# A change to a kernel

A Trainium2 kernel in Tile. Each change is traced through the code before it is run; then its result is given, and at the end why.

## The inputs

From the reference program:

~~~python
kernel_name = 'mk_hybrid_d2_jaxref_r4_2a8d07'
~~~

The reference program's inputs, by name, type and shape:

~~~text
L0_attn_a_x: float32 [2, 2048, 256]
L0_attn_a_W_in: float32 [256, 512]
L0_attn_a_W_xproj: float32 [256, 128]
L0_attn_a_W_dt: float32 [64, 256]
L0_attn_a_b_dt: float32 [256]
L0_attn_a_W_out: float32 [256, 256]
L0_attn_a_b_out: float32 [256]
L0_attn_a_W_res: float32 [256, 32]
L0_attn_a_A_log: float32 [16]
L0_attn_b_attn_W: float32 [256, 512]
L0_attn_b_attn_b: float32 [512]
L0_attn_b_freq_W: float32 [512, 64]
L0_attn_b_freq_b: float32 [64]
L0_attn_b_out_W: float32 [128, 256]
L0_attn_b_out_b: float32 [256]
L0_attn_b_proj_W: float32 [256, 256]
L0_attn_b_proj_b: float32 [256]
L0_attn_b_identity: float32 [256]
L0_ffn_slot_init: float32 [64, 256]
L0_ffn_w1: float32 [512, 128]
L0_ffn_b1: float32 [128]
L0_ffn_w2: float32 [128, 64]
L0_ffn_b2: float32 [64]
L0_ffn_tau: float32 [1]
L0_ffn_Wih: float32 [768, 256]
L0_ffn_Whh: float32 [768, 256]
L0_ffn_bih: float32 [768]
L0_ffn_bhh: float32 [768]
L0_ffn_wq: float32 [256, 64]
L0_ffn_bq: float32 [64]
L0_ffn_wk: float32 [256, 64]
L0_ffn_bk: float32 [64]
L0_ffn_wv: float32 [256, 256]
L0_ffn_bv: float32 [256]
L0_ffn_ln_g: float32 [256]
L0_ffn_ln_b: float32 [256]
L0_ffn_wvp: float32 [256, 256]
L0_ffn_bvp: float32 [256]
L0_ffn_wo: float32 [256, 256]
L0_ffn_bo: float32 [256]
L1_attn_a_W_in: float32 [1024, 256]
L1_attn_a_conv_w: float32 [512, 4]
L1_attn_a_conv_b: float32 [512]
L1_attn_a_k_ssm: float32 [512, 1024]
L1_attn_a_D_skip: float32 [512]
L1_attn_a_W_out: float32 [256, 512]
L1_attn_b_Wq: float32 [256, 256]
L1_attn_b_Wk: float32 [256, 256]
L1_attn_b_Wv: float32 [256, 256]
L1_attn_b_Wo: float32 [256, 256]
L1_ffn_W1: float32 [1024, 256]
L1_ffn_b1: float32 [1024]
L1_ffn_W2: float32 [256, 1024]
L1_ffn_b2: float32 [256]
~~~

## The kernel

This version passes the check below. Parts that the changes do not touch are left out, as marked.

~~~python
import math
from contextlib import ExitStack
import concourse.bass as bass
import concourse.tile as tile
from concourse import mybir
from concourse.bass import ds
from concourse.masks import make_causal_mask, make_identity
from concourse._compat import with_exitstack
F32 = mybir.dt.float32
AF = mybir.ActivationFunctionType
ALU = mybir.AluOpType
AX = mybir.AxisListType
PSUM = bass.MemoryType.PSUM
DRAM = bass.MemoryType.DRAM
P = 128
B, S, D = 2, 2048, 256
NT = B * S
NI = NT // P
NB = S // P
CH = 512
NCH = NT // CH
LN_EPS = 1e-5
N = 16
TS = 16
SUBS = 4
CSCALE = 2.0**30
SMALL = 1e-10
MAG_EPS = 1e-8
LN10 = math.log(10.0)
LOG_EXP = "natural_log_exp_and_others"
MAGIC = 12582912.0
TWO_PI_HI = 6.28125
TWO_PI_LO = 2.0 * math.pi - TWO_PI_HI
PI_BELOW = 3.1415925
L_CONV = 1024
TOEP = L_CONV + P
KREV = 1280
MASKED = -1e30
BF16 = mybir.dt.bfloat16
HALF = P // 2
GROUPS = 32
TG = 16
F32R = mybir.dt.float32r
def new(pool, shape, name, **kw):
    return pool.tile(list(shape), F32, name=name, tag=name, **kw)
class Kernel:
    def __init__(self, tc, ins):
        self.tc, self.nc, self.a = tc, tc.nc, ins
    def constants(self, pool):
        nc = self.nc
        self.ident = new(pool, [P, P], "ident")
        make_identity(nc, self.ident)
        self.ones1 = new(pool, [1, P], "ones1")
        nc.vector.memset(self.ones1, 1.0)
    def load(self, pool, name, shape=None, pat=None, eng=None, **kw):
        ap = self.a[name]
        if pat is not None:
            ap = ap.rearrange(pat, **kw)
        t = new(pool, shape or ap.shape, "w_" + name)
        (eng or self.nc.sync).dma_start(out=t, in_=ap)
        return t
    def load_row(self, pool, name):
        return self.load(pool, name, pat="(o n) -> o n", o=1)
    def load_cols(self, pool, name):
        n = self.a[name].shape[0]
        p = min(n, P)
        t = new(pool, [p, n // p], "w_" + name)
        with self.nc.allow_non_contiguous_dma(reason="a short vector"):
            self.nc.sync.dma_start(out=t, in_=self.a[name].rearrange("(k p) -> p k", p=p))
        return t
    def load_bcast(self, pool, name, parts=P):
        n = self.a[name].shape[0]
        t = new(pool, [parts, n], "w_" + name)
        self.nc.sync.dma_start(
            out=t, in_=self.a[name].rearrange("(o n) -> o n", o=1).to_broadcast([parts, n])
        )
        return t
    def rsqrt(self, pool, out, v, name):
        nc = self.nc
        y = new(pool, v.shape, name + "_y")
        nc.scalar.activation(y, v, AF.Sqrt)
        nc.vector.reciprocal(y, y)
        w = new(pool, v.shape, name + "_w")
        nc.vector.tensor_tensor(w, v, y, ALU.mult)
        nc.vector.tensor_tensor(w, w, y, ALU.mult)
        nc.vector.tensor_scalar(w, w, -0.5, 1.5, ALU.mult, ALU.add)
        nc.vector.tensor_tensor(out, y, w, ALU.mult)
    def norm_transpose(self, pool, psum, src, tiles, xT, xtok=None, lo=None):
        nc = self.nc
        G = min(8, len(tiles))
        for g0 in range(0, len(tiles), G):
            group = tiles[g0 : g0 + G]
            xs = [src(i) for i in group]
            mv = new(pool, [P, G, 2], "ln_mv")
            for j, x in enumerate(xs):
                st = new(pool, [P, 6], "ln_st")
                nc.vector.bn_stats(st, x)
                nc.vector.bn_aggr(mv[:, j, :], st)
            ve = new(pool, [P, G], "ln_ve")
            nc.vector.tensor_scalar(ve, mv[:, :, 1], LN_EPS, None, ALU.add)
            rs = new(pool, [P, G], "ln_rs")
            self.rsqrt(pool, rs, ve, "ln")
            for j0 in range(0, G, 2):
                ps = new(psum, [P, 2, 2, P], "ps_tr")
                for j in (j0, j0 + 1):
                    if xtok is None:
                        xn = new(pool, [P, D], "ln_xn")
                    else:
                        xn = xtok[:, group[j], 0:D]
                    nc.vector.tensor_scalar(
                        xn, xs[j], mv[:, j, 0:1], rs[:, j : j + 1], ALU.subtract, ALU.mult
                    )
                    for k in range(2):
                        nc.tensor.transpose(ps[:, j - j0, k, :], xn[:, k * P : (k + 1) * P], self.ident)
                c0 = (g0 + j0) * P
                turned = lambda t: t[:, :, c0 : c0 + 2 * P].rearrange("p k (j t) -> p j k t", j=2)
                if lo is None:
                    nc.scalar.copy(turned(xT), ps)
                else:
                    self.split(pool, ps, turned(xT), turned(lo))
    def add_to_x(self, i, ps):
        self.nc.vector.tensor_tensor(self.x[:, i, :], self.x[:, i, :], ps, ALU.add)
    def scan_tables(self, zs, dtd, dxd, tabd):
        tc, nc = self.tc, self.nc
        with ExitStack() as c:
            wp = c.enter_context(tc.tile_pool(name="sa_w", bufs=1))
            tp = c.enter_context(tc.tile_pool(name="sa_t", bufs=2))
            lp = c.enter_context(tc.tile_pool(name="sa_ln", bufs=3))
            xp = c.enter_context(tc.tile_pool(name="sa_x", bufs=16))
            pp = c.enter_context(tc.tile_pool(name="sa_ps", bufs=4, space=PSUM))
            pt = c.enter_context(tc.tile_pool(name="sa_pt", bufs=2, space=PSUM))
# ... lines 132 to 136 left out
            hp = c.enter_context(tc.tile_pool(name="sa_h", bufs=2))
# ... lines 138 to 141 left out
            def src(i):
                t = new(xp, [P, D], "sa_xi")
                nc.sync.dma_start(out=t, in_=self.a["x"][i * P : (i + 1) * P, :])
                return t
# ... lines 146 to 197 left out
        nc.scalar.activation(e, ps, AF.Abs, bias=bias)
# ... lines 199 to 207 left out
        acc = new(pool, sh, "sp_a")
# ... lines 209 to 213 left out
    def scan(self, y, dtd, dxd, tabd):
        tc, nc = self.tc, self.nc
        V, A, G = nc.vector, nc.scalar, nc.gpsimd
        J, TURN = 64, TG * GROUPS
        with ExitStack() as c:
            cp = c.enter_context(tc.tile_pool(name="sc_c", bufs=1))
            wp = c.enter_context(tc.tile_pool(name="sc_w", bufs=2))
            yp = c.enter_context(tc.tile_pool(name="sc_y", bufs=2))
            pp = c.enter_context(tc.tile_pool(name="sc_ps", bufs=1, space=PSUM))
            py = c.enter_context(tc.tile_pool(name="sc_py", bufs=2, space=PSUM))
            pa = c.enter_context(tc.tile_pool(name="sc_pa", bufs=1, space=PSUM))
# ... lines 225 to 304 left out
            def load(t0, j):
                tc_, ng, dx, cs = tg[j]
                for d, t in ((dtd, ng), (dxd, dx)):
                    for b in range(B):
                        ap = d[:, ds(t0 + b * S, TG), :].rearrange("r t j -> r (t j)")
                        nc.sync.dma_start(
                            out=t[b * 64 : (b + 1) * 64].rearrange("p t j -> p (t j)"),
                            in_=ap.unsqueeze(0).to_broadcast([16, 4, TG * J]),
                        )
            def rows(t0, j):
                A.copy(tg[j][0], tabs[:, :, ds(t0, TG)])
            def picked(j, k2):
                V.tensor_tensor(
                    tg[j][3][:, k2], tg[j][0][:, 2 + k2, :].unsqueeze(2).to_broadcast([P, TG, 8]),
                    pick.rearrange("p b r -> p (b r)").unsqueeze(1).to_broadcast([P, TG, 8]), ALU.mult,
                )
            def decay(j, s0, n, what):
                ng = tg[j][1][:, s0 : s0 + n]
                if what == 0:
                    A.activation(ng, ng, AF.Exp, scale=aneg)
                else:
                    A.activation(ng, ng, AF.Identity, scale=0.125, bias=-0.125)
            def drive(j, k, k2, o):
                A.activation(
                    bx[o][:, k2], tg[j][2][:, k], AF.Identity, scale=tg[j][0][:, k2, k : k + 1],
                    bias=0.0 if k2 else SMALL,
                )
            hc, hd = new(pp, [P, 2], "hc"), new(pp, [P, 2], "hd")
            w = lambda sh, name: new(wp, [P, *sh], name)
            wa = lambda name: new(pa, [P, J], name)
            def step(k, g, before, act_gap, dve_gap):
                tc_, ng, dx, cs = tg[g]
                ng = ng[:, k]
# ... lines 338 to 410 left out
                V.scalar_tensor_tensor(kd[o], kc, 0.5, dl, ALU.mult, ALU.add)
            def project(g, k, yps):
                for k2 in range(2):
                    nc.tensor.matmul(
                        yps[:, k, :], hist[g][:, k, k2], tg[g][3][:, k2, k], start=k2 == 0, stop=k2 == 1
                    )
            def outputs(t0, yps):
                ys = new(yp, [J, B, 4, TG], "ys")
                V.tensor_copy(ys, yps.rearrange("p t (b r) -> p b r t", b=B))
                for r in range(4):
                    nc.sync.dma_start(
                        out=yv[(r % 2) * J : (r % 2 + 1) * J, r // 2, :, ds(t0, TG)], in_=ys[:, :, r]
                    )
# ... lines 424 to 431 left out
            with tc.For_i(0, S, TURN) as iv:
                A.preload_act_table_set(LOG_EXP)
                with tc.manual_schedule():
                    late = None
                    for g in range(GROUPS):
# ... lines 437 to 439 left out
                        def act_gap(k):
                            for k2 in range(2):
                                if k + 1 < TG:
                                    drive(j, k + 1, k2, (k + 1) % 2)
                                else:
                                    drive(nxt, 0, k2, 0)
                            if k == 1:
                                rows(iv + (g + 1) * TG, nxt)
                            if 3 <= k < 11:
                                decay(nxt, (k - 3) // 2 * 4, 4, (k - 3) % 2)
                        def dve_gap(k):
                            if k == 1 and late is not None:
                                outputs(*late)
                            if k in (3, 4):
                                picked(nxt, k - 3)
                        for k in range(TG):
                            def before():
                                if k:
                                    project(j, k - 1, yps)
                                elif late is not None:
                                    project(1 - j, TG - 1, late[1])
# ... lines 461 to 464 left out
    def sublayer_a(self):
        tc, nc = self.tc, self.nc
        with ExitStack() as c:
            dp = c.enter_context(tc.tile_pool(name="a_dram", bufs=1, space=DRAM))
            kp = c.enter_context(tc.tile_pool(name="a_keep", bufs=1))
            tabd = dp.tile([96, NT], F32, name="tabd", tag="tabd")
            dtd = dp.tile([4, NT + TG, 64], F32, name="dtd", tag="dtd")
            dxd = dp.tile([4, NT + TG, 64], F32, name="dxd", tag="dxd")
# ... lines 473 to 480 left out
            pp = c.enter_context(tc.tile_pool(name="a_ps", bufs=4, space=PSUM))
# ... lines 482 to 489 left out
    def open_x(self):
        self.x = new(self.xpool(), [P, NI, D], "x")
    def load_x(self, src):
        xv = src.rearrange("(i p) d -> p i d", p=P)
        for i in range(0, NI, 4):
            self.nc.sync.dma_start(out=self.x[:, i : i + 4, :], in_=xv[:, i : i + 4, :])
    def router_weights(self, pool):
        tc, nc = self.tc, self.nc
        V, A = nc.vector, nc.scalar
# ... lines 499 to 516 left out
        with tc.tile_pool(name="rw_t", bufs=1) as tp, tc.tile_pool(name="rw_ps", bufs=1, space=PSUM) as pp:
# ... lines 518 to 553 left out
    def router(self):
        tc, nc = self.tc, self.nc
        V, A = nc.vector, nc.scalar
        w = self.r
        with ExitStack() as c:
            kp = c.enter_context(tc.tile_pool(name="r_k", bufs=1))
            lp = c.enter_context(tc.tile_pool(name="r_ln", bufs=3))
            tp = c.enter_context(tc.tile_pool(name="r_t", bufs=2))
            pt = c.enter_context(tc.tile_pool(name="r_pt", bufs=2, space=PSUM))
            pp = c.enter_context(tc.tile_pool(name="r_ps", bufs=3, space=PSUM))
            pa = c.enter_context(tc.tile_pool(name="r_pa", bufs=1, space=PSUM))
# ... lines 565 to 619 left out
            for b in range(B):
                rows = slice(b * 64, (b + 1) * 64)
                for i in range(NB):
# ... lines 623 to 626 left out
                    self.add_to_x(b * NB + i, ps[:, :D])
    def transposed(self, pool, pt, t, name):
        ps = new(pt, [P, 2, P], "ps_tr")
        for k in range(2):
            self.nc.tensor.transpose(ps[:, k, :], t[:, k * P : (k + 1) * P], self.ident)
        out = new(pool, [P, 2, P], name)
        self.nc.vector.tensor_copy(out, ps)
        return out
    def slots(self, tp, pp, pt, si_ps):
        nc = self.nc
        V, A = nc.vector, nc.scalar
        w = self.r
        slot = w["slot"]
        def product(lhs, rhs, n, bias=None, n0=0):
            ps = new(pp, [P, CH], "ps")
            o = ps[:, :n]
            if bias is not None:
                nc.tensor.matmul(o, self.ones1, bias, start=True, stop=False)
            for k in range(2):
                nc.tensor.matmul(
                    o, lhs[:, k, :], rhs[:, k, n0 : n0 + n], start=bias is None and k == 0, stop=k == 1
                )
            return o
# ... lines 650 to 690 left out
        ps = new(pt, [P, P], "ps_tr")
# ... lines 692 to 716 left out
    def bias_rows(self, pool, row, name, n):
        nc = self.nc
        V = nc.vector
        t = pool.tile([P, n], BF16, name=name, tag=name)
# ... lines 721 to 723 left out
        for k in range(3):
            piece = pool.tile([1, n], BF16, name=f"{name}_{k}", tag=f"{name}_{k}")
# ... lines 726 to 730 left out
    def sublayer_b(self):
        tc, nc = self.tc, self.nc
        V, A, G = nc.vector, nc.scalar, nc.gpsimd
        TURN, H = 1.0 / (2.0 * math.pi), 64
        with ExitStack() as c:
            kp = c.enter_context(tc.tile_pool(name="b_k", bufs=1))
# ... lines 737 to 740 left out
            ones_b = kp.tile([P, P], BF16, name="b_ones", tag="b_ones")
# ... lines 742 to 757 left out
            def before_first(k):
                n = 2**k
                G.tensor_copy(ab[k % 2][:H, :, 0:n], front[:H, 1:2].unsqueeze(2).to_broadcast([H, B, n]))
            def put(k, b, t, w, ps, move):
                n = 2**k
                wa = min(w, S - n - t)
                if wa > 0:
                    move(0, ab[k % 2][:H, b, t + n : t + n + wa], ps[:H, :wa])
                move(1, ab[k % 2][H:, b, t : t + w], ps[H:, :w])
            with ExitStack() as c2:
                lp = c2.enter_context(tc.tile_pool(name="b_ln", bufs=3))
                xp = c2.enter_context(tc.tile_pool(name="b_x", bufs=1))
                pt = c2.enter_context(tc.tile_pool(name="b_pt", bufs=2, space=PSUM))
                pp = c2.enter_context(tc.tile_pool(name="b_ps", bufs=4, space=PSUM))
# ... lines 772 to 785 left out
                def product(out, lhsT, rhs):
                    for k in range(2):
                        nc.tensor.matmul(out, lhsT(k), rhs(k), start=k == 0, stop=k == 1)
                def turned(w):
                    t = new(xp, [P, 2, P], "b_wT", bufs=2)
                    ps = new(pt, [P, 2, 2, P], "ps_tr")
                    for k in range(2):
                        nc.tensor.transpose(ps[:, 0, k, :], w[:, k * P : (k + 1) * P], self.ident)
                    A.copy(t, ps[:, 0])
                    return t
# ... lines 796 to 817 left out
                    def move(half, out, in_):
                        rows = slice(half * H, (half + 1) * H)
                        if half:
                            V.tensor_scalar(out, in_, front[rows, 0:1], None, ALU.add)
                        else:
                            A.activation(out, in_, AF.Identity, bias=front[rows, 0:1])
# ... lines 824 to 832 left out
            tp = c.enter_context(tc.tile_pool(name="b_t", bufs=3))
            yp = c.enter_context(tc.tile_pool(name="b_y", bufs=12))
            pf = c.enter_context(tc.tile_pool(name="b_pf", bufs=2, space=PSUM))
            pz = c.enter_context(tc.tile_pool(name="b_pz", bufs=4, space=PSUM))
            px = c.enter_context(tc.tile_pool(name="b_px", bufs=2, space=PSUM))
            c.enter_context(tc.manual_schedule(engines={mybir.EngineType.PE}))
            def phases(k, t0, b):
                f = new(pf, [P, CH], "ps_f")
                nc.tensor.matmul(f, total, ab[k % 2][:, b, t0 : t0 + CH], start=True, stop=True)
                return self.sine(tp, f, fb)
            def level(k, t0, b, sc):
                last, out = k == LEVELS - 1, []
                wide = D if last else 3 * P
                for j0 in range(0, 4, 2):
                    mx, zs = new(tp, [P, 2], "b_mx"), []
                    for j in (j0, j0 + 1):
# ... lines 849 to 853 left out
                        V.tensor_reduce(
                            mx[:, j - j0 : j - j0 + 1], z[:, 0:D], AX.X, ALU.max, apply_absolute_value=True
                        )
                        zs.append((b * NB + t0 // P + j, z))
                    V.tensor_scalar(mx, mx, 1e-6, None, ALU.add)
                    V.reciprocal(mx, mx)
                    for j, (i, z) in enumerate(zs):
                        if last:
                            y = new(yp, [P, D], "b_y")
                            V.scalar_tensor_tensor(y, z[:, 0:D], mx[:, j : j + 1], v[:, i, :], ALU.mult, ALU.mult)
                        else:
                            y = new(yp, [P, P], "b_abt")
                            A.activation(y, z[:, D:], AF.Copy, scale=mx[:, j : j + 1])
                        out.append(y)
                return out
            def turn_ab(k, t0, b, ys):
                for j0 in range(0, 4, 2):
                    ps = new(px, [P, D], "ps_x")
                    for j in range(2):
                        nc.tensor.transpose(ps[:, j * P : (j + 1) * P], ys[j0 + j], self.ident)
                    put(
                        k + 1, b, t0 + j0 * P, 2 * P, ps,
                        lambda half, out, in_: A.copy(out, in_) if half else V.tensor_copy(out, in_),
                    )
            def turn_y(y):
                ps = new(px, [P, D], "ps_x")
                for k in range(2):
                    nc.tensor.transpose(ps[:, k * P : (k + 1) * P], y[:, k * P : (k + 1) * P], self.ident)
                yT = new(yp, [P, 2, P], "b_yT")
                A.copy(yT.rearrange("p k t -> p (k t)"), ps)
                return yT
            def project(i, yT):
                ps = new(px, [P, D], "ps_x")
                for k in range(2):
                    nc.tensor.matmul(ps, yT[:, k], pw[:, k], start=k == 0, stop=False)
                nc.tensor.matmul(ps, ones_b, pb, start=False, stop=True)
                self.add_to_x(i, ps)
            LEVELS = S.bit_length() - 1
            todo = [(k, t0, b) for k in range(LEVELS) for t0 in range(S - CH, -1, -CH) for b in range(B)]
            ahead = [phases(*todo[0]), phases(*todo[1])]
            done, ready = None, []
            def turns():
                for args in ready:
                    project(*args)
                del ready[:]
                if done is not None:
                    (k, t0, b), ys = done
                    if k < LEVELS - 1:
                        turn_ab(k, t0, b, ys)
                    else:
                        ready.extend((b * NB + t0 // P + j, turn_y(y)) for j, y in enumerate(ys))
            for g, what in enumerate(todo):
                if what[1:] == (S - CH, 0) and what[0] < LEVELS - 1:
                    before_first(what[0] + 1)
                if g + 2 < len(todo):
                    ahead.append(phases(*todo[g + 2]))
                ys = level(*what, ahead[g])
                turns()
                done = what, ys
            turns()
            done = None
            turns()
    def sine(self, pool, f, bias):
        nc = self.nc
        V, A = nc.vector, nc.scalar
        u = new(pool, [P, CH], "sn_u")
        A.activation(u, f, AF.Identity, bias=bias)
        k = new(pool, [P, CH], "sn_k")
        V.tensor_scalar(k, u, MAGIC, None, ALU.add)
        V.scalar_tensor_tensor(u, k, MAGIC, u, ALU.subtract, ALU.subtract)
        A.activation(u, u, AF.Sin, scale=-2.0 * PI_BELOW)
        return u
    def sublayer_c(self):
        tc, nc = self.tc, self.nc
        V, A, G = nc.vector, nc.scalar, nc.gpsimd
        E, TAPS = 4, L_CONV // P
        Q = P // 4
        W = L_CONV + P + P - Q
        with ExitStack() as c:
            dp = c.enter_context(tc.tile_pool(name="c_dram", bufs=1, space=DRAM))
            yd = dp.tile([E * P, NB, B, P], F32, name="c_yd", tag="c_yd")
            xd = dp.tile([E * P, NT], F32, name="c_xd", tag="c_xd")
            kp = c.enter_context(tc.tile_pool(name="c_k", bufs=1))
            xT = new(kp, [P, 2, NT], "c_xT")
            wi = self.load(kp, "C_W_inT", pat="(k p) n -> p k n", p=P)
            wo = self.load(kp, "C_W_outT", pat="(k p) n -> p k n", p=P)
            cw = self.load(kp, "C_conv_w", pat="(k p) n -> p k n", p=P)
            cb = self.load_cols(kp, "C_conv_b")
            dk = self.load_cols(kp, "C_D_skip")
            xring = [new(kp, [P, P, TAPS + NB, B], f"c_x{j}") for j in range(2)]
            for t in xring:
                G.memset(t[:, :, 0:TAPS], 0.0)
            kb = c.enter_context(tc.tile_pool(name="c_kb", bufs=3))
            kr = self.a["C_krev"]
            def kernels(e, g):
                t = new(kb, [P, 4, W], "toep")
                for r in range(2):
                    first = kr.offset + (e * P + 4 * g + 2 * r) * KREV
                    (nc.scalar if r else nc.sync).dma_start(
                        out=t[r * (P - Q) : r * (P - Q) + Q, 2 * r : 2 * r + 2],
                        in_=bass.AP(kr.tensor, first, [[1, Q], [KREV, 2], [1, W]]),
                    )
                a, b = t[:, 0:2], t[:, 2:4]
                V.tensor_copy(a[Q : 2 * Q, :, 0 : W - Q], a[0:Q, :, Q:W])
                V.tensor_copy(a[2 * Q : P, :, 0 : W - 3 * Q], a[0 : 2 * Q, :, 2 * Q : W - Q])
                A.copy(b[2 * Q : 3 * Q, :, Q:W], b[3 * Q : P, :, 0 : W - Q])
                A.copy(b[0 : 2 * Q, :, 3 * Q : W], b[2 * Q : P, :, Q : W - 2 * Q])
                return t
            with tc.tile_pool(name="c_ln", bufs=2) as lp, tc.tile_pool(name="c_pl", bufs=2, space=PSUM) as pl:
                self.norm_transpose(lp, pl, lambda i: self.x[:, i, :], list(range(NI)), xT)
            tp = c.enter_context(tc.tile_pool(name="c_t", bufs=2))
            xp = c.enter_context(tc.tile_pool(name="c_xin", bufs=3))
            pp = c.enter_context(tc.tile_pool(name="c_ps", bufs=2, space=PSUM))
            pt = c.enter_context(tc.tile_pool(name="c_pt", bufs=1, space=PSUM))
            pc = c.enter_context(tc.tile_pool(name="c_pc", bufs=2, space=PSUM))
            po = c.enter_context(tc.tile_pool(name="c_po", bufs=1, space=PSUM))
            c.enter_context(tc.manual_schedule(engines={mybir.EngineType.PE}))
            last = [None]
            def produce(e, ch):
                b, i0, cs = ch // 4, ch % 4 * 4, slice(ch * CH, (ch + 1) * CH)
                ps = new(pp, [P, CH], "ps")
                for k in range(2):
                    nc.tensor.matmul(ps, wi[:, k, e * P : (e + 1) * P], xT[:, k, cs], start=k == 0, stop=k == 1)
                xin = new(xp, [P, 3 + CH], "c_xi")
                if i0 == 0:
                    V.memset(xin[:, 0:3], 0.0)
                else:
                    V.tensor_copy(xin[:, 0:3], last[0][:, CH : CH + 3])
                A.copy(xin[:, 3:], ps)
                last[0] = xin
                acc = new(tp, [P, CH], "c_acc")
                V.tensor_scalar(acc, xin[:, 0:CH], cw[:, e, 0:1], cb[:, e : e + 1], ALU.mult, ALU.add)
                for j in range(1, 4):
                    V.scalar_tensor_tensor(acc, xin[:, j : j + CH], cw[:, e, j : j + 1], acc, ALU.mult, ALU.add)
                xs = new(tp, [P, CH], "c_xs")
                A.activation(xs, acc, AF.Silu)
                G.dma_start(out=xd[e * P : (e + 1) * P, cs], in_=xs)
                return e, ch, xs
            def turn(e, ch, xs):
                b, i0 = ch // 4, ch % 4 * 4
                ps = new(pt, [P, 4, P], "ps_t")
                for j in range(4):
                    nc.tensor.transpose(ps[:, j, :], xs[:, j * P : (j + 1) * P], self.ident)
                V.tensor_copy(
                    xring[e % 2][:, :, TAPS + i0 : TAPS + i0 + 4, b], ps.rearrange("p j c -> p c j")
                )
            def convolve(e, g, t, ps):
                x = xring[e % 2]
                for m in range(TAPS + 1):
                    for j in range(4):
                        lo = L_CONV - m * P + j // 2 * (P - Q)
                        nc.tensor.matmul(
                            ps[j * 32 : (j + 1) * 32, g % 4, :],
                            x[:, 4 * g + j, TAPS - m : TAPS - m + NB, :].rearrange("p i b -> p (i b)"),
                            t[:, j, lo : lo + P], start=m == 0, stop=m == TAPS,
                        )
            def leave(e, g, ps):
                ys = new(tp, [P, 4, P], "c_ys")
                A.copy(ys, ps[:, :, ::-1])
                rows = slice(e * P + 4 * g, e * P + 4 * g + 16)
                A.dma_start(out=yd[rows].rearrange("(s j) i b t -> (j i b) s t", j=4), in_=ys)
            def finish(e, ch):
                b, i0, cs = ch // 4, ch % 4 * 4, slice(ch * CH, (ch + 1) * CH)
                yc, xs = new(tp, [P, CH], "c_yc"), new(tp, [P, CH], "c_xs")
                G.dma_start(out=yc.rearrange("p (i t) -> p i t", t=P), in_=yd[e * P : (e + 1) * P, i0 : i0 + 4, b])
                G.dma_start(out=xs, in_=xd[e * P : (e + 1) * P, cs])
                ps = new(pp, [P, CH], "ps")
                z0 = E * P + e * P
                for k in range(2):
                    nc.tensor.matmul(ps, wi[:, k, z0 : z0 + P], xT[:, k, cs], start=k == 0, stop=k == 1)
                sz = new(tp, [P, CH], "c_acc")
                A.activation(sz, ps, AF.Silu)
                V.scalar_tensor_tensor(yc, xs, dk[:, e : e + 1], yc, ALU.mult, ALU.add)
                V.tensor_tensor(yc, yc, sz, ALU.mult)
                return e, ch, yc
            def project(e, ch, yc):
                for j0 in range(0, 4, 2):
                    ps = new(po, [P, 2, D], "ps_o")
                    for j in (j0, j0 + 1):
                        nc.tensor.matmul(
                            ps[:, j - j0], yc[:, j * P : (j + 1) * P], wo[:, e, :], start=True, stop=True
                        )
                    i = ch * 4 + j0
                    V.tensor_tensor(self.x[:, i : i + 2, :], self.x[:, i : i + 2, :], ps, ALU.add)
            due = []
            def later(step, *todo):
                for f, args in due:
                    f(*args)
                due[:] = [(step, a) for a in todo]
            for ch in range(NCH):
                t = produce(0, ch)
                later(turn, t)
            later(turn)
            for e in range(E):
                for g in range(P // 4):
                    t = kernels(e, g)
                    if g % 4 == 0:
                        ps = new(pc, [P, 4, P], "ps_c")
                    convolve(e, g, t, ps)
                    if g % 4 == 3:
                        leave(e, g - 3, ps)
                    if g % 4 == 0:
                        work = []
                        if e + 1 < E:
                            work.append((turn, produce(e + 1, g // 4)))
                        if e > 0:
                            work.append((project, finish(e - 1, g // 4)))
                    elif g % 4 == 2:
                        for f, args in work:
                            f(*args)
            for ch in range(NCH):
                t = finish(E - 1, ch)
                later(project, t)
            later(project)
    def ternary_weights(self, pool):
        tc, nc = self.tc, self.nc
        V = nc.vector
        w = self.f = {}
        w["b1"] = self.load_cols(pool, "G_b1")
        w["ones"] = pool.tile([P, P], BF16, name="t_onesb", tag="t_onesb")
        V.memset(w["ones"], 1.0)
        with tc.tile_pool(name="t_t", bufs=1) as tp, tc.tile_pool(name="t_ps", bufs=1, space=PSUM) as pp:
            ones = new(tp, [P, P], "t_ones")
            V.memset(ones, 1.0)
            for n in ("W1T", "W2T"):
                t3 = self.load(tp, "G_" + n, pat="(k p) n -> p k n", p=P)
                w[n] = pool.tile(list(t3.shape), F32R, name="t_" + n, tag="t_" + n)
                t = t3.rearrange("p k n -> p (k n)")
                sm = new(tp, [P, 1], "t_sm")
                V.tensor_reduce(sm, t, AX.X, ALU.add, apply_absolute_value=True)
                ps = new(pp, [P, 1], "t_tot")
                nc.tensor.matmul(ps, ones, sm, start=True, stop=True)
                g = new(tp, [P, 1], "t_g")
                V.tensor_scalar(g, ps, 1.0 / (P * t.shape[1]), 1e-5, ALU.mult, ALU.add)
                V.reciprocal(g, g)
                V.tensor_scalar(t, t, g, MAGIC, ALU.mult, ALU.add)
                V.tensor_scalar(t, t, MAGIC, 1.0, ALU.subtract, ALU.min)
                V.tensor_scalar(w[n].rearrange("p k n -> p (k n)"), t, -1.0, None, ALU.max)
            w["b2"] = self.bias_rows(pool, self.load_row(tp, "G_b2"), "t_b2", D)
    def feed_forward(self, out=None):
        tc, nc = self.tc, self.nc
        V, A = nc.vector, nc.scalar
        w = self.f
        FF = 8
        r32 = lambda pool, shape, name: pool.tile(list(shape), F32R, name=name, tag=name)
        with ExitStack() as c:
            kp = c.enter_context(tc.tile_pool(name="f_k", bufs=1))
            lp = c.enter_context(tc.tile_pool(name="f_ln", bufs=3))
            tp = c.enter_context(tc.tile_pool(name="f_t", bufs=4))
            hp = c.enter_context(tc.tile_pool(name="f_h", bufs=2))
            pt = c.enter_context(tc.tile_pool(name="f_pt", bufs=2, space=PSUM))
            pp = c.enter_context(tc.tile_pool(name="f_ps", bufs=4, space=PSUM))
            po = c.enter_context(tc.tile_pool(name="f_po", bufs=2, space=PSUM))
            xT = [r32(kp, [P, 2, NT], f"f_xT{s}") for s in range(2)]
            self.norm_transpose(lp, pt, lambda i: self.x[:, i, :], list(range(NI)), xT[0], lo=xT[1])
            for ch in range(NCH):
                hT = [r32(hp, [P, FF, CH], f"f_hT{s}") for s in range(2)]
                for f in range(FF):
                    ps = new(pp, [P, CH], "ps")
                    for k in range(2):
                        for s in range(2):
                            nc.tensor.matmul(
                                ps, w["W1T"][:, k, f * P : (f + 1) * P], xT[s][:, k, ch * CH : (ch + 1) * CH],
                                start=k + s == 0, stop=k + s == 2,
                            )
# ... lines 1119 to 1121 left out
                for j in range(4):
                    i = ch * 4 + j
                    ps = new(po, [P, D], "ps_o")
                    for f in range(FF):
                        for s in range(2):
# ... lines 1127 to 1131 left out
                    self.add_to_x(i, ps)
                    if out is not None:
                        nc.sync.dma_start(out=out[i * P : (i + 1) * P, :], in_=self.x[:, i, :])
    def split(self, pool, x, hi, lo, eng=None):
        self.nc.scalar.copy(hi, x)
        (eng or self.nc.vector).tensor_tensor(lo, x, hi.bitcast(F32), ALU.subtract)
    def attention_inputs(self, qd, kd, vd):
        tc, nc = self.tc, self.nc
        V, A, G = nc.vector, nc.scalar, nc.gpsimd
        with ExitStack() as c:
            kp = c.enter_context(tc.tile_pool(name="di_k", bufs=1))
            lp = c.enter_context(tc.tile_pool(name="di_ln", bufs=2))
            hp = c.enter_context(tc.tile_pool(name="di_h", bufs=2))
            tp = c.enter_context(tc.tile_pool(name="di_t", bufs=2))
            pl = c.enter_context(tc.tile_pool(name="di_pl", bufs=2, space=PSUM))
            pq = c.enter_context(tc.tile_pool(name="di_pq", bufs=4, space=PSUM))
            pv = c.enter_context(tc.tile_pool(name="di_pv", bufs=2, space=PSUM))
# ... lines 1149 to 1169 left out
            for ch in range(NCH):
# ... lines 1171 to 1174 left out
                for dst, n in ((qd, "WqP"), (kd, "WkP")):
# ... lines 1176 to 1189 left out
                    halves = [tp.tile([P, 2, CH], F32R, name=f"d_half{j}", tag=f"d_half{j}") for j in range(2)]
# ... lines 1191 to 1204 left out
    def sublayer_d(self):
        tc, nc = self.tc, self.nc
        V, A, G = nc.vector, nc.scalar, nc.gpsimd
        HR, ROWS = 64, 66
        r32 = lambda pool, shape, name: pool.tile(list(shape), F32R, name=name, tag=name)
        with ExitStack() as c:
            dp = c.enter_context(tc.tile_pool(name="d_dram", bufs=1, space=DRAM))
            qd = dp.tile([B, 16, 2, 16, S], F32, name="d_qd", tag="d_qd")
            kd = dp.tile([B, 16, 2, 16, S], F32, name="d_kd", tag="d_kd")
            vd = dp.tile([NT, D], F32, name="d_vd", tag="d_vd")
            sd = dp.tile([32, 2, 4 * CH], F32, name="d_sd", tag="d_sd")
            kp = c.enter_context(tc.tile_pool(name="d_k", bufs=1))
# ... lines 1217 to 1227 left out
            KR, QR = 6, 3
# ... lines 1229 to 1237 left out
            qp = c.enter_context(tc.tile_pool(name="d_q", bufs=1))
# ... lines 1239 to 1241 left out
            tp = c.enter_context(tc.tile_pool(name="d_t", bufs=2))
            jp = c.enter_context(tc.tile_pool(name="d_j", bufs=1))
            op = c.enter_context(tc.tile_pool(name="d_o", bufs=3))
            sp = c.enter_context(tc.tile_pool(name="d_s", bufs=6))
            pm = c.enter_context(tc.tile_pool(name="d_pm", bufs=3, space=PSUM))
            pe = c.enter_context(tc.tile_pool(name="d_pe", bufs=3, space=PSUM))
            po = c.enter_context(tc.tile_pool(name="d_po", bufs=1, space=PSUM))
            px = c.enter_context(tc.tile_pool(name="d_px", bufs=1, space=PSUM))
            wo = self.load(kp, "D_WoP", pat="(k p) n -> p k n", p=P)
            def stack(t, src, b, g, blk, order):
                for r, half in enumerate(order):
                    nc.sync.dma_start(
                        out=t[r * 16 : (r + 1) * 16].bitcast(F32),
                        in_=src[b, g * 4 : g * 4 + 4, half, :, blk * CH : (blk + 1) * CH].rearrange("h c t -> c h t"),
                    )
# ... lines 1257 to 1307 left out
                def values(kt, q0, prs):
                    for hh in range(4):
                        nc.tensor.matmul(
                            o[hh * 32 : (hh + 1) * 32, q0:], ve[:, kt, hh, :], prs[hh][:, q0:],
                            start=kt == 0, stop=kt == nk - 1,
                        )
# ... lines 1314 to 1342 left out
            def normalize(unit, on):
                b, g, ch = unit[:3]
                rc = new(tp, [P, CH], "d_rc")
                ap = sd[(b * 4 + g) * 4 + ch, 1].rearrange("(h t) -> h t", h=4)
                for hh in range(4):
                    G.dma_start(
                        out=rc[hh * 32 : (hh + 1) * 32], in_=ap[hh : hh + 1].to_broadcast([32, CH])
                    )
                G.tensor_tensor(on, on, rc, ALU.mult)
            def project(unit, on):
                b, g, ch = unit[:3]
                for i0 in range(0, 4, 2):
                    ps = new(px, [P, CH], "ps_x")
                    for i in (i0, i0 + 1):
                        nc.tensor.matmul(
                            ps[:, (i - i0) * D : (i - i0 + 1) * D], on[:, i * P : (i + 1) * P], wo[:, g, :],
                            start=True, stop=True,
                        )
                    n = b * NB + ch * 4 + i0
                    V.tensor_tensor(
                        self.x[:, n : n + 2, :], self.x[:, n : n + 2, :],
                        ps.rearrange("p (i d) -> p i d", i=2), ALU.add,
                    )
# ... lines 1366 to 1379 left out
                def filler(share):
                    ready = total if share >= 0.85 else min(total - 1, math.ceil(total * share / 0.7))
                    while todo is not None and state[0] < ready:
                        next(todo)
                        state[0] += 1
# ... lines 1385 to 1395 left out
def kernel_body(ctx: ExitStack, tc: tile.TileContext, ins, out):
    k = Kernel(tc, ins)
    k.constants(ctx.enter_context(tc.tile_pool(name="const", bufs=1)))
    k.xpool = lambda: ctx.enter_context(tc.tile_pool(name="xpool", bufs=1, side="right"))
    k.sublayer_a()
    with tc.tile_pool(name="rw", bufs=1) as rw:
# ... lines 1402 to 1406 left out
    with tc.tile_pool(name="tw", bufs=1) as tw:
# ... lines 1408 to 1411 left out
def layouts(inputs):
# ... lines 1413 to 1415 left out
    A = "L0_attn_a_"
    o["A_W_in"] = a[A + "W_in"]
    xp = a[A + "W_xproj"]
# ... lines 1419 to 1427 left out
    o["A_h0"] = np.tile(h0.astype(np.float32)[:, None, :], (1, 4, 1)).reshape(128)
    F = "L0_ffn_"
# ... lines 1430 to 1437 left out
    C = "L1_attn_a_"
# ... lines 1439 to 1445 left out
    G = "L1_ffn_"
# ... lines 1447 to 1466 left out
    o["D_cos"], o["D_sin"] = np.tile(tc, (4, 1)), np.tile(ts, (4, 1))
    return {k: np.ascontiguousarray(v) for k, v in o.items()}
def kernel(**inputs):
# ... lines 1470 to 1472 left out
    arrays, args = {}, {}
    for name, a in layouts(inputs).items():
        arrays[f"in_{name}"] = a
        args[name] = nc.dram_tensor(f"in_{name}", a.shape, mybir.dt.from_np(a.dtype), kind="ExternalInput").ap()
    out = nc.dram_tensor("out_x", [NT, D], F32, kind="ExternalOutput").ap()
# ... lines 1478 to 1482 left out
~~~

## The check

Each version is built for the chip and then run in the instruction-level simulator with its race detector on. The run must end, and the outputs must be finite and agree with the reference within bounds. A version can fail by a data race, a semaphore race, a deadlock, NaN or inf, wrong values, a read of memory that it has not written, or a refusal by the build. The simulator fills memory that was never written with NaN and refuses most reads of bytes that still belong to an earlier tile. Tile gives a tile its slot at its first write; tiles of one tag take their slots in the order in which the code first writes them, while other ready work may be reordered; a deadlock over slots is found when the kernel is built.

## Change 1, to the kernel above

~~~diff
--- before.py
+++ after.py
@@ -945,20 +945,23 @@
                 G.memset(t[:, :, 0:TAPS], 0.0)
             kb = c.enter_context(tc.tile_pool(name="c_kb", bufs=3))
             kr = self.a["C_krev"]
-            def kernels(e, g):
-                t = new(kb, [P, 4, W], "toep")
+            toeps = {}
+            def load_toep(s):
+                e, g = s // 32, s % 32
+                t = toeps[s] = new(kb, [P, 4, W], "toep")
                 for r in range(2):
                     first = kr.offset + (e * P + 4 * g + 2 * r) * KREV
-                    (nc.scalar if r else nc.sync).dma_start(
+                    nc.sync.dma_start(
                         out=t[r * (P - Q) : r * (P - Q) + Q, 2 * r : 2 * r + 2],
                         in_=bass.AP(kr.tensor, first, [[1, Q], [KREV, 2], [1, W]]),
                     )
+            def fill_toep(s):
+                t = toeps[s]
                 a, b = t[:, 0:2], t[:, 2:4]
                 V.tensor_copy(a[Q : 2 * Q, :, 0 : W - Q], a[0:Q, :, Q:W])
+                A.copy(b[2 * Q : 3 * Q, :, Q:W], b[3 * Q : P, :, 0 : W - Q])
                 V.tensor_copy(a[2 * Q : P, :, 0 : W - 3 * Q], a[0 : 2 * Q, :, 2 * Q : W - Q])
-                A.copy(b[2 * Q : 3 * Q, :, Q:W], b[3 * Q : P, :, 0 : W - Q])
                 A.copy(b[0 : 2 * Q, :, 3 * Q : W], b[2 * Q : P, :, Q : W - 2 * Q])
-                return t
             with tc.tile_pool(name="c_ln", bufs=2) as lp, tc.tile_pool(name="c_pl", bufs=2, space=PSUM) as pl:
                 self.norm_transpose(lp, pl, lambda i: self.x[:, i, :], list(range(NI)), xT)
             tp = c.enter_context(tc.tile_pool(name="c_t", bufs=2))
@@ -966,39 +969,49 @@
             pp = c.enter_context(tc.tile_pool(name="c_ps", bufs=2, space=PSUM))
             pt = c.enter_context(tc.tile_pool(name="c_pt", bufs=1, space=PSUM))
             pc = c.enter_context(tc.tile_pool(name="c_pc", bufs=2, space=PSUM))
-            po = c.enter_context(tc.tile_pool(name="c_po", bufs=1, space=PSUM))
-            c.enter_context(tc.manual_schedule(engines={mybir.EngineType.PE}))
-            last = [None]
-            def produce(e, ch):
-                b, i0, cs = ch // 4, ch % 4 * 4, slice(ch * CH, (ch + 1) * CH)
-                ps = new(pp, [P, CH], "ps")
+            po = c.enter_context(tc.tile_pool(name="c_po", bufs=2, space=PSUM))
+            c.enter_context(tc.manual_schedule())
+            last, held = [None], {}
+            def x_project(e, ch):
+                ps = held["x"] = new(pp, [P, CH], "ps")
                 for k in range(2):
-                    nc.tensor.matmul(ps, wi[:, k, e * P : (e + 1) * P], xT[:, k, cs], start=k == 0, stop=k == 1)
-                xin = new(xp, [P, 3 + CH], "c_xi")
-                if i0 == 0:
+                    nc.tensor.matmul(
+                        ps, wi[:, k, e * P : (e + 1) * P], xT[:, k, ch * CH : (ch + 1) * CH],
+                        start=k == 0, stop=k == 1,
+                    )
+            def x_tap(e, j):
+                xin, acc = held["xin"], held["acc"]
+                V.scalar_tensor_tensor(acc, xin[:, j : j + CH], cw[:, e, j : j + 1], acc, ALU.mult, ALU.add)
+            def x_first(e, ch):
+                xin = held["xin"] = new(xp, [P, 3 + CH], "c_xi")
+                if ch % 4 == 0:
                     V.memset(xin[:, 0:3], 0.0)
                 else:
                     V.tensor_copy(xin[:, 0:3], last[0][:, CH : CH + 3])
-                A.copy(xin[:, 3:], ps)
+                A.copy(xin[:, 3:], held["x"])
                 last[0] = xin
-                acc = new(tp, [P, CH], "c_acc")
+                acc = held["acc"] = new(tp, [P, CH], "c_acc")
                 V.tensor_scalar(acc, xin[:, 0:CH], cw[:, e, 0:1], cb[:, e : e + 1], ALU.mult, ALU.add)
-                for j in range(1, 4):
-                    V.scalar_tensor_tensor(acc, xin[:, j : j + CH], cw[:, e, j : j + 1], acc, ALU.mult, ALU.add)
-                xs = new(tp, [P, CH], "c_xs")
-                A.activation(xs, acc, AF.Silu)
-                G.dma_start(out=xd[e * P : (e + 1) * P, cs], in_=xs)
-                return e, ch, xs
-            def turn(e, ch, xs):
+                x_tap(e, 1)
+            def x_rest(e):
+                x_tap(e, 2)
+                x_tap(e, 3)
+            def x_silu(e, ch):
+                xs = held["xs"] = new(tp, [P, CH], "c_xs")
+                A.activation(xs, held["acc"], AF.Silu)
+                G.dma_start(out=xd[e * P : (e + 1) * P, ch * CH : (ch + 1) * CH], in_=xs)
+            def x_turn():
+                ps = held["t"] = new(pt, [P, 4, P], "ps_t")
+                for j in range(4):
+                    nc.tensor.transpose(ps[:, j, :], held["xs"][:, j * P : (j + 1) * P], self.ident)
+            def x_keep(e, ch):
                 b, i0 = ch // 4, ch % 4 * 4
-                ps = new(pt, [P, 4, P], "ps_t")
-                for j in range(4):
-                    nc.tensor.transpose(ps[:, j, :], xs[:, j * P : (j + 1) * P], self.ident)
                 V.tensor_copy(
-                    xring[e % 2][:, :, TAPS + i0 : TAPS + i0 + 4, b], ps.rearrange("p j c -> p c j")
+                    xring[e % 2][:, :, TAPS + i0 : TAPS + i0 + 4, b], held["t"].rearrange("p j c -> p c j")
                 )
-            def convolve(e, g, t, ps):
-                x = xring[e % 2]
+            def convolve(s, ps):
+                e, g = s // 32, s % 32
+                x, t = xring[e % 2], toeps.pop(s)
                 for m in range(TAPS + 1):
                     for j in range(4):
                         lo = L_CONV - m * P + j // 2 * (P - Q)
@@ -1007,64 +1020,111 @@
                             x[:, 4 * g + j, TAPS - m : TAPS - m + NB, :].rearrange("p i b -> p (i b)"),
                             t[:, j, lo : lo + P], start=m == 0, stop=m == TAPS,
                         )
-            def leave(e, g, ps):
+            def leave(s, ps):
                 ys = new(tp, [P, 4, P], "c_ys")
                 A.copy(ys, ps[:, :, ::-1])
-                rows = slice(e * P + 4 * g, e * P + 4 * g + 16)
-                A.dma_start(out=yd[rows].rearrange("(s j) i b t -> (j i b) s t", j=4), in_=ys)
-            def finish(e, ch):
-                b, i0, cs = ch // 4, ch % 4 * 4, slice(ch * CH, (ch + 1) * CH)
-                yc, xs = new(tp, [P, CH], "c_yc"), new(tp, [P, CH], "c_xs")
+                G.dma_start(
+                    out=yd[4 * s : 4 * s + 16].rearrange("(s j) i b t -> (j i b) s t", j=4), in_=ys
+                )
+            def y_load(e, ch):
+                b, i0 = ch // 4, ch % 4 * 4
+                yc, xs = held["yc"], held["yx"] = new(tp, [P, CH], "c_yc"), new(tp, [P, CH], "c_xs")
                 G.dma_start(out=yc.rearrange("p (i t) -> p i t", t=P), in_=yd[e * P : (e + 1) * P, i0 : i0 + 4, b])
-                G.dma_start(out=xs, in_=xd[e * P : (e + 1) * P, cs])
-                ps = new(pp, [P, CH], "ps")
+                G.dma_start(out=xs, in_=xd[e * P : (e + 1) * P, ch * CH : (ch + 1) * CH])
+            def y_gate(e, ch):
+                ps = held["z"] = new(pp, [P, CH], "ps")
                 z0 = E * P + e * P
                 for k in range(2):
-                    nc.tensor.matmul(ps, wi[:, k, z0 : z0 + P], xT[:, k, cs], start=k == 0, stop=k == 1)
-                sz = new(tp, [P, CH], "c_acc")
-                A.activation(sz, ps, AF.Silu)
-                V.scalar_tensor_tensor(yc, xs, dk[:, e : e + 1], yc, ALU.mult, ALU.add)
-                V.tensor_tensor(yc, yc, sz, ALU.mult)
-                return e, ch, yc
-            def project(e, ch, yc):
+                    nc.tensor.matmul(
+                        ps, wi[:, k, z0 : z0 + P], xT[:, k, ch * CH : (ch + 1) * CH], start=k == 0, stop=k == 1
+                    )
+            def y_silu():
+                sz = held["sz"] = new(tp, [P, CH], "c_acc")
+                A.activation(sz, held["z"], AF.Silu)
+            def y_join(e):
+                yc = held["yc"]
+                V.scalar_tensor_tensor(yc, held["yx"], dk[:, e : e + 1], yc, ALU.mult, ALU.add)
+                V.tensor_tensor(yc, yc, held["sz"], ALU.mult)
+            def y_project(e):
+                yc = held["yc"]
+                held["o"] = []
                 for j0 in range(0, 4, 2):
                     ps = new(po, [P, 2, D], "ps_o")
                     for j in (j0, j0 + 1):
                         nc.tensor.matmul(
                             ps[:, j - j0], yc[:, j * P : (j + 1) * P], wo[:, e, :], start=True, stop=True
                         )
-                    i = ch * 4 + j0
+                    held["o"].append(ps)
+            def y_add(ch):
+                for j, ps in enumerate(held["o"]):
+                    i = ch * 4 + 2 * j
                     V.tensor_tensor(self.x[:, i : i + 2, :], self.x[:, i : i + 2, :], ps, ALU.add)
-            due = []
-            def later(step, *todo):
-                for f, args in due:
-                    f(*args)
-                due[:] = [(step, a) for a in todo]
+            load_toep(0)
+            load_toep(1)
+            x_project(0, 0)
             for ch in range(NCH):
-                t = produce(0, ch)
-                later(turn, t)
-            later(turn)
-            for e in range(E):
-                for g in range(P // 4):
-                    t = kernels(e, g)
-                    if g % 4 == 0:
-                        ps = new(pc, [P, 4, P], "ps_c")
-                    convolve(e, g, t, ps)
-                    if g % 4 == 3:
-                        leave(e, g - 3, ps)
-                    if g % 4 == 0:
-                        work = []
-                        if e + 1 < E:
-                            work.append((turn, produce(e + 1, g // 4)))
-                        if e > 0:
-                            work.append((project, finish(e - 1, g // 4)))
-                    elif g % 4 == 2:
-                        for f, args in work:
-                            f(*args)
+                x_first(0, ch)
+                if ch + 1 < NCH:
+                    x_project(0, ch + 1)
+                x_rest(0)
+                x_silu(0, ch)
+                x_turn()
+                x_keep(0, ch)
+            fill_toep(0)
+            out = None
+            for s in range(32 * E):
+                e, q, r = s // 32, s % 32 // 4, s % 4
+                more, done = e + 1 < E, e > 0
+                if s + 2 < 32 * E:
+                    load_toep(s + 2)
+                if r == 0:
+                    before, out = out, new(pc, [P, 4, P], "ps_c")
+                    if more:
+                        x_project(e + 1, q)
+                elif r == 1 and done:
+                    y_gate(e - 1, q)
+                elif r == 3:
+                    if more:
+                        x_turn()
+                    if done:
+                        y_project(e - 1)
+                if s + 1 < 32 * E:
+                    fill_toep(s + 1)
+                convolve(s, out)
+                if r == 0:
+                    if before is not None:
+                        leave(s - 4, before)
+                    if done:
+                        y_load(e - 1, q)
+                    if more:
+                        x_first(e + 1, q)
+                elif r == 1:
+                    if done:
+                        y_silu()
+                    if more:
+                        x_rest(e + 1)
+                elif r == 2:
+                    if more:
+                        x_silu(e + 1, q)
+                    if done:
+                        y_join(e - 1)
+                else:
+                    if more:
+                        x_keep(e + 1, q)
+                    if done:
+                        y_add(q)
+            leave(32 * E - 4, out)
+            y_load(E - 1, 0)
+            y_gate(E - 1, 0)
             for ch in range(NCH):
-                t = finish(E - 1, ch)
-                later(project, t)
-            later(project)
+                y_silu()
+                y_join(E - 1)
+                if ch + 1 < NCH:
+                    y_gate(E - 1, ch + 1)
+                y_project(E - 1)
+                if ch + 1 < NCH:
+                    y_load(E - 1, ch + 1)
+                y_add(ch)
     def ternary_weights(self, pool):
         tc, nc = self.tc, self.nc
         V = nc.vector
~~~

### Trace

1. The hunks in order.
 - `kernels` becomes `load_toep(s)` and `fill_toep(s)`, with `toeps` holding the tiles. Tag "toep" stays at 3 slots. Both loads go on `nc.sync`, and two copies swap places.
 - `po` goes from 1 to 2 buffers. `manual_schedule()` now covers all engines instead of PE. `produce` becomes `x_project`, `x_first`, `x_rest`, `x_silu`; `turn` becomes `x_turn`, `x_keep`. State passes through `held`. Tags touched: "ps", "c_xi", "c_acc", "c_xs", "ps_t".
 - `convolve` takes `s` and pops the tile. `leave` takes `s` and writes `yd` from the GpSimd queue instead of the Activation queue.
 - `finish` becomes `y_load`, `y_gate`, `y_silu`, `y_join`; `project` becomes `y_project`, `y_add`. Tags: "c_yc", "c_xs", "ps", "c_acc", "ps_o".
 - The driver is one loop over `s` in 0..127, with a prologue and an epilogue.

2. Space. PSUM: "ps" 2, "ps_t" 1, "ps_c" 2, "ps_o" 2. Each tile is at most 2 KiB per partition, so 7 of 8 banks are used. `sublayer_b` opens 2 + 4 + 2 = 8 inside its own stack, so no outer pool holds a bank across sublayers of that form. No SBUF pool grows: "toep" is 4 × 1248 × 4 = 19968 bytes in 3 slots, as before.

3. Toep ring. Is a tile overwritten while still read?
 - Before the loop: `load_toep(0)`, `load_toep(1)`, `fill_toep(0)`.
 - s=0: load 2, fill 1, `convolve(0)` pops 0.
 - s=1: load 3 takes the slot of 0. Its last readers, the matmuls of `convolve(0)`, are earlier in the code, so the DMA waits on them and nothing later.
 - s=64: load 66 takes the slot of 63, fill 65, convolve 64.
 - s=126: no load, since 128 < 128 is false; fill 127. s=127: no fill, pop 127.
 Every key is loaded, then filled, then popped once.

4. Fill copies. `b[2 * Q : 3 * Q]` reads `b[3 * Q : P]`, which the r=1 DMA wrote at partitions 96..127. `b[0 : 2 * Q]` then reads partitions 64..127 over columns 32 to 1183. Partitions 64..95 have columns 32..1247 from the first copy and 96..127 are loaded whole. The `a` pair uses other bytes (index 0:2), so the swap between Vector and Scalar copies changes no data. Within each engine the dependent copy still comes second, with a tracked read after write.

5. Prologue, `held`. ch=0: `x_first` reads `held["x"]` from `x_project(0, 0)`; only afterwards does `x_project(0, 1)` rebind it. `x_tap` 1 runs in `x_first`, taps 2 and 3 in `x_rest`, all on the `acc` of this chunk. `x_silu`, `x_turn`, `x_keep` follow. ch=7 makes no further projection. At ch=4 the memset branch is taken, matching the old `i0 == 0`. Each "ps" is read before the second later one is written, so two slots suffice.

6. The chained assignment `yc, xs = held["yc"], held["yx"] = new(...), new(...)` gives the same tuple to both targets, so `yc` is "c_yc" and `yx` is "c_xs". Names agree with `y_join` and `y_project`.

7. Main loop, middle trip e=1, q=3, s=44..47.
 - s=44: `x_project(2, 3)`, fill 45, `convolve(44)`, `leave(40, before)`, `y_load(0, 3)`, `x_first(2, 3)`.
 - s=45: `y_gate(0, 3)`, fill, convolve, `y_silu`, `x_rest(2)`.
 - s=46: fill, convolve, `x_silu(2, 3)`, `y_join(0)`.
 - s=47: `x_turn`, `y_project(0)`, fill, convolve, `x_keep(2, 3)`, `y_add(3)`.
 Each held value is written before its reader and not rebound between: `acc` is live s=44..46, `sz` 45..46, `xs` 46..47, `yc` 44..47.

8. Could full program order deadlock over slots?
 - "c_acc": `acc`, `sz` alternate. The next `acc` at s=48 needs the old `acc`, read at 46.
 - "c_xs": `yx` at 44, `xs` at 46. The next `yx` at 48 needs the old `yx`, read at 46; the next `xs` at 50 needs the old one, read by transposes at 47 and by the `xd` DMA.
 - "c_xi": three slots; chunk n's tail is read by chunk n+1's `x_first`, before n+3 appears.
 - "ps_o": two taken in `y_project`, both read in `y_add` of the same trip. "ps_t": one, freed by `x_keep`.
 - "ps_c": group k needs group k-2 read. `leave` of k-2 is written in the first trip of group k-1.
 All waits point backwards in the code, so an order equal to the code's has no cycle.

9. `leave` rows. The old start was e*128 + 4*g; the new is `4 * s` with s = 32e + g, the same number. At s=4 it is called with 0 and the tile of groups 0..3; the last call uses 124, rows 496..511, inside 512. In `before, out = out, new(...)` the right side is evaluated first, so `before` is the finished tile.

10. DRAM order. `y_load(e - 1, 0)` at s=32e reads all 128 rows of `yd` for e-1. The last 16 come from `leave(32e - 4, before)`, written just before it in the same trip. Is the shared queue enough? The Trainium skill's page "DMA: Bandwidth & Descriptors" says two DMAs on one queue are not ordered and a completion wait is needed. `yd` is a tile of pool "c_dram", so this read after write is tracked and gets that wait from Tile. `xd` rows of e-1 were written one e earlier, or in the prologue for e=0. In the epilogue `leave(32 * E - 4, out)` precedes `y_load(E - 1, 0)`.

11. Legality of the moved DMA. It goes SBUF to DRAM, F32 to F32, 128 partitions with 4 runs of 512 bytes each: 512 runs. (j i b) has strides 4096, 256, 128 with sizes 4, 16, 2, which merge into one stride of 128. GpSimd never touches PSUM here, since `ys` is in SBUF.

12. Ring of inputs. `x_keep(e + 1, q)` writes `xring[(e + 1) % 2]`, read last by the convolutions of e-1, all of them earlier. Chunk 7 is kept at s=32e+31, after that trip's convolution and before `convolve(32(e+1))`. The pad columns 0:TAPS keep the memset zeros.

13. PSUM conflicts. `leave` reads the bank of group k-1 while `convolve` writes that of group k: different banks. Inside a "ps_c" tile the four j write four quadrants, and each quadrant's nine matmuls finish before the next `g % 4` begins with start. PE order is that of the code. The Trainium skill's page on PSUM says a `first_mm` clears only bits, so finished columns stay.

14. Epilogue. ch=0: `y_silu` reads z of 0, `y_join`, `y_gate(3, 1)` rebinds z after its read, `y_project` reads yc of 0, `y_load(3, 1)` rebinds yc afterwards, `y_add(0)`. ch=7 skips gate and load. The new "c_yc" goes into the slot of two chunks ago, already consumed. Every chunk is added to `self.x` exactly once per e: q=0..7 for e-1=0..2, here for 3.

15. Weighing. Nothing found fails. The riskiest new access is `y_load(e - 1, 0)` right behind the delayed `leave`; it is closed by the order `leave(s - 4, before)` then `y_load` plus the tracked DRAM tile `yd`. The residual risk is full manual scheduling with GpSimd DMAs in it, yet every dependency and slot wait points backwards. The forecast is a pass.

Verdict before the run: it passes the check (chance of passing: 91 in 100).

### Result

The version passed the check.

## Why change 1 passed

A near version produced NaN or inf:

~~~text
NonfiniteError: c_yd_53713 has 8192 nan elements, 12.5%
~~~

From that version to this one:

~~~diff
--- before.py
+++ after.py
@@ -1080,6 +1080,4 @@
                 if r == 0:
                     before, out = out, new(pc, [P, 4, P], "ps_c")
-                    if done:
-                        y_load(e - 1, q)
                     if more:
                         x_project(e + 1, q)
@@ -1097,4 +1095,6 @@
                     if before is not None:
                         leave(s - 4, before)
+                    if done:
+                        y_load(e - 1, q)
                     if more:
                         x_first(e + 1, q)
~~~

The place that could most easily have broken is the first trip of each `e` after the first, s = 32, 64 and 96. `leave` is now delayed: the group finished at r == 3 goes out only at the next r == 0, through `leave(s - 4, before)`. In that trip `y_load(e - 1, 0)` reads all 128 rows of `yd[e * P : (e + 1) * P, i0 : i0 + 4, b]` for the previous `e`, and the last 16 of them come from that very `leave`.

The passing version writes `leave(s - 4, before)` first and `y_load(e - 1, q)` after it. `yd` is a tile, so Tile records a read after write and supplies the wait. The Trainium skill says that a shared queue alone would not order two DMAs.

The near version has `y_load` above `convolve` and so above `leave`. Tile takes dependencies in code order, so the load waited for no write of those rows. One load covers 128 × 512 = 65536 elements; 16 rows × 512 = 8192, which is 12.5%, exactly the message's count on `c_yd`. For q > 0 every row of e - 1 has already left, so only q = 0 is exposed. The message does not name the trip; s = 32 is likely.

The epilogue keeps the same order: `leave(32 * E - 4, out)`, then `y_load(E - 1, 0)`.

The trace in hindsight. The forecast was right. Step 10 decided it: it found that the last 16 rows come from the `leave` "written just before it in the same trip", and it refused to rest on the queue. The near version's 8192 elements confirm its 16 rows. Step 9 supplies the matching row numbers, with 496..511 the last.

Step 8 argued the slots of the main tags but did not walk "c_yc" or "c_ys"; step 14 touches "c_yc" in the epilogue only. The pass settles, for build and simulator, the open doubt of step 15 about full manual scheduling with GpSimd DMAs. No deciding step rested on left-out lines. A chip run is not run.

To carry over. When a software pipeline delays a write to a DRAM tile past the end of its group, check at each outer boundary that the delayed write stands in the code before the first load that covers its rows.
